# A change to a kernel

A Trainium2 kernel in raw Bass. Each change is traced through the code before it is run; then its result is given, and at the end why.

## The inputs

From the reference program:

~~~python
kernel_name = 'mk_dlrm_tower_d1_rec_r8_059f27'
~~~

The reference program's inputs, by name, type and shape:

~~~text
dense_ctx: float32 [2048, 16]
ids: int32 [2048, 26]
tbl_0: float32 [12500, 32]
tbl_1: float32 [1000, 32]
tbl_2: float32 [1250, 32]
tbl_3: float32 [1250, 32]
tbl_4: float32 [1250, 32]
tbl_5: float32 [1000, 32]
tbl_6: float32 [12500, 32]
tbl_7: float32 [1250, 32]
tbl_8: float32 [12500, 32]
tbl_9: float32 [1250, 32]
tbl_10: float32 [12500, 32]
tbl_11: float32 [12500, 32]
tbl_12: float32 [12500, 32]
tbl_13: float32 [125000, 32]
tbl_14: float32 [12500, 32]
tbl_15: float32 [125000, 32]
tbl_16: float32 [1000, 32]
tbl_17: float32 [12500, 32]
tbl_18: float32 [125000, 32]
tbl_19: float32 [12500, 32]
tbl_20: float32 [125000, 32]
tbl_21: float32 [1250, 32]
tbl_22: float32 [1250, 32]
tbl_23: float32 [125000, 32]
tbl_24: float32 [1250, 32]
tbl_25: float32 [1250, 32]
W_top1: float32 [272, 512]
b_top1: float32 [512]
W_top2: float32 [512, 256]
b_top2: float32 [256]
W_top3: float32 [256, 1]
L0_rec_W1: float32 [128, 26, 26]
L0_rec_b1: float32 [128]
L0_rec_W2: float32 [128, 128, 26]
L0_rec_b2: float32 [128]
~~~

## The kernel

This version passes the check below.

~~~python
from contextlib import ExitStack
import concourse.bass as bass
from concourse import mybir
F32 = mybir.dt.float32
BF16 = mybir.dt.bfloat16
I32 = mybir.dt.int32
U32 = mybir.dt.uint32
ALU = mybir.AluOpType
ACT = mybir.ActivationFunctionType
P = 128
F = 26
K = 32
Q4 = P // K
NB = 2048
BLK = 2 * P
BLOCKS = NB // BLK
TILES = NB // P
OCT = 4
H = 128
D1, D2, DC = 512, 256, 16
C, X, Y = 0, 10, 18
GROUPS = ((C, X), (X, Y), (Y, F))
ARRIVAL = ((X, Y), (Y, F), (C, X))
def place(segs, c):
    out = []
    for s in segs:
        out.append((c,) + s)
        c += (s[1] - s[0]) * (s[3] - s[2])
    return out, c
SEG_XY, C_ONE = place([(X, Y, Y, F)], F)
SEG_IN, NQ = place([(l, l + 1, l, hi) for lo, hi in GROUPS for l in range(lo, hi)], C_ONE + 1)
LO0, HI0 = X, C_ONE
LO1, HI1 = C_ONE, NQ
R0, R1 = HI0 - LO0, HI1 - LO1
NF = F - X
N0 = 1 + X
N1 = 1 + F
GJ = P // NF
S_0, S_1 = 0, N0
S_AB = N0 + N1
NS = S_AB + 2
V1_C = 0
V1_X = V1_C + X * F
V1_Y = V1_X + (Y - X) * (F - X)
V1_U = V1_Y + (F - Y) ** 2
V1W = V1_U + 1
DPARTS = "hhmmlh"
WPARTS = "hmhmhl"
assert R0 <= P and R1 <= P and N0 * Q4 * 8 <= 512 and N1 * Q4 * 4 <= 512 and V1W <= 512
def weight_scale(np):
    w = np.zeros((P, NS), np.float32)
    w[NF:R0, S_0:S_0 + N0] = 1.0
    w[0, S_1 + 1:S_1 + N1] = 1.0
    for c, l, _, _, hi in SEG_IN:
        lo = next(a for a, b in GROUPS if b == hi)
        for m in range(l, hi):
            r = c - LO1 + m - l
            w[r, S_1] = 0.5 if l == m else 1.0
            for j in range(F):
                if not lo <= j < m:
                    w[r, S_1 + 1 + j] = 1.0 / {1: 6, 2: 2, 3: 1}[len({l, m, j})]
    w[:GJ * NF, S_AB] = 1.0
    w[:(X - GJ) * NF, S_AB + 1] = 1.0
    return w
def dlrm_program(nc, ids, tables, dense_t, w1, w2t, b1, b2, wt1, bt1, wt2, bt2, wt3, scale, ident, out):
    with ExitStack() as ctx:
        def sb(name, shape, dt=F32):
            return ctx.enter_context(nc.sbuf_tensor(name + "_sb", shape, dt))
        def sem(name):
            return ctx.enter_context(nc.semaphore(name))
        bank = ctx.enter_context(nc.psum_tensor("bank", [P, 8, 512], F32))
        T_BANK = (0, 1)
        HALF_BANK = (2, 3)
        TOP_BANK = (4, 5)
        Z_BANK = (7, 6)
        T = sb("sums", [P, NS, BLK])
        T0, T1, GA = T[:, S_0:S_0 + N0], T[:, S_1:S_1 + N1], T[:, S_AB:NS]
        SP = T[:, :, P:P + P]
        Q_W = NQ * K
        shared = sb("shared", [P, max(F * V1W, Q_W + NS * H)])
        V1 = shared[:, 0:F * V1W].rearrange("p (j x) -> p j x", x=V1W)
        V = shared[:, Q_W:Q_W + NS * H].rearrange("p (s h) -> p s h", h=H)
        Q = [sb("products0", [P, NQ, K])[:], shared[:, 0:Q_W].rearrange("p (c b) -> p c b", b=K)]
        BD = [sb(f"blockdiag{u}", [P, K, Q4, N1]) for u in range(2)]
        E = [sb(f"embedding{u}", [P, F * K]) for u in range(2)]
        idx_all = sb("idx_all", [P, NB // P, F], I32)
        idx = [sb(f"idx{u}", [P, F], I32) for u in range(2)]
        w1_sb = sb("w1", [P, F, F])
        w1s = sb("w1_sym", [P, V1W])
        w2_sb = sb("w2", [P, F, H])
        scale_sb = sb("scale", [P, NS])
        ident_sb = sb("ident", [P, P])
        b_sb = sb("cin_bias", [P, 2])
        bk_sb = sb("cin_bias_k", [P, 2])
        dense_parts = sb("dense_parts", [len(DPARTS) * DC, NB], BF16)
        wt1d_parts = sb("w_top1_dense_parts", [len(WPARTS) * DC, D1], BF16)
        wt1_sb = sb("w_top1", [P, 2, D1])
        bt1_sb = sb("b_top1", [P, D1 // P])
        wt2_sb = sb("w_top2", [P, D1 // P, D2])
        bt2_sb = sb("b_top2", [P, D2 // P])
        wt3_sb = sb("w_top3", [P, D2 // P])
        M1, M2 = D1 // P, D2 // P
        top = sb("top_activations", [P, 2 + M1 + M2, BLK])
        z_sb, h1_sb, h2_sb = top[:, 0:2], top[:, 2:2 + M1], top[:, 2 + M1:2 + M1 + M2]
        dense_f32 = top[0:DC].rearrange("p c b -> p (c b)")[:, 0:NB]
        early = Q[0][0:DC].rearrange("p c b -> p (c b)")
        dense_mid = early[:, 0:NB // 2].bitcast(BF16)
        dense_low = early[:, NB // 2:NB].bitcast(BF16)
        wt1d_f32 = early[:, NB:NB + D1]
        wt1d_mid = early[:, NB + D1:NB + D1 + D1 // 2].bitcast(BF16)
        wt1d_low = early[:, NB + D1 + D1 // 2:NB + 2 * D1].bitcast(BF16)
        y_sb = sb("y", [1, BLK])
        s_ids = sem("ids_loaded")
        s_w1load = sem("w1_loaded")
        s_w2load = [sem(f"w2_loaded{n}") for n in range(2)]
        s_cload = sem("constants_loaded")
        s_tload = sem("top_weights_loaded")
        s_zero = sem("blockdiag_zeroed")
        s_dload = sem("dense_loaded")
        s_cast = sem("dense_part_rounded")
        s_rest = sem("dense_rest_ready")
        s_parts = sem("dense_parts_spread")
        s_w1s = sem("w1_sym_ready")
        s_v1 = sem("v1_products_ready")
        s_v1c = [sem("v1_copied_by_act"), sem("v1_copied_by_dve")]
        s_add = sem("weight_sums_step")
        s_vt = sem("weights_transposed")
        s_v = sem("weights_scaled")
        s_bk = sem("cin_bias_ready")
        s_idx = [sem(f"tile_indices_copied{u}") for u in range(2)]
        s_emb = [[sem(f"embeddings_gathered{u}_{n}") for n in range(3)] for u in range(2)]
        s_et = [sem(f"embeddings_transposed{u}") for u in range(2)]
        s_q0 = [sem(f"rows0_operands_ready{u}") for u in range(2)]
        s_q1 = [sem(f"rows1_operands_ready{u}") for u in range(2)]
        s_p0 = sem("octet_rows0_ready")
        s_p1 = [sem(f"half_rows1_ready{u}") for u in range(2)]
        s_e0 = [sem(f"rows0_copied{r}") for r in range(2)]
        s_e1 = [sem(f"rows1_copied{k}") for k in range(2)]
        s_gab = sem("gram_ab_moved")
        s_z2 = sem("z2_ready")
        s_z1 = sem("z1_ready")
        s_zc = sem("z_copied")
        s_h1 = sem("h1_ready")
        s_h1c = sem("h1_copied")
        s_h2 = sem("h2_ready")
        s_h2c = sem("h2_copied")
        s_y = sem("y_ready")
        s_yc = sem("y_copied")
        s_out = sem("y_stored")
        FREE = 1
        HALVES = 2 * OCT
        SLABS = [*range(S_1 + 1), *range(S_AB, NS), *range(S_1 + 1, S_AB)]
        QUADS = -(-NS // 4)
        W_BANKS = 6
        COLS = (slice(0, P), slice(P, BLK))
        block = ctx.enter_context(nc.Block())
        @block.sync
        def _(sp):
            sp.dma_start(w1_sb[:], w1).then_inc(s_w1load, 16)
            sp.dma_start(w1s[:, V1W - 1:V1W], b1).then_inc(s_w1load, 16)
            sp.dma_start(w2_sb[:, 0:6, :], w2t[:, 0:6, :]).then_inc(s_w2load[0], 16)
            sp.dma_start(w2_sb[:, 6:F, :], w2t[:, 6:F, :]).then_inc(s_w2load[1], 16)
            for dst, src in ((scale_sb[:], scale), (ident_sb[:], ident), (b_sb[:, 0:1], b1), (b_sb[:, 1:2], b2)):
                sp.dma_start(dst, src).then_inc(s_cload, 16)
            sp.dma_start(dense_f32, dense_t).then_inc(s_dload, 16)
            sp.dma_start(wt1d_f32, wt1[2 * H:2 * H + DC]).then_inc(s_dload, 16)
            for dst, src in ((wt1_sb[:], wt1[0:2 * H].rearrange("(c p) n -> p c n", p=P)),
                             (wt2_sb[:], wt2.rearrange("(c p) n -> p c n", p=P)),
                             (bt1_sb[:], bt1), (bt2_sb[:], bt2), (wt3_sb[:], wt3)):
                sp.dma_start(dst, src).then_inc(s_tload, 16)
            sp.wait_ge(s_cast, 6)
            for parts, dst, src in ((DPARTS, dense_parts, {"h": dense_parts[0:DC], "m": dense_mid, "l": dense_low}),
                                    (WPARTS, wt1d_parts, {"h": wt1d_parts[0:DC], "m": wt1d_mid, "l": wt1d_low})):
                for n in range(1, len(parts)):
                    sp.dma_start(dst[n * DC:(n + 1) * DC, :], src[parts[n]]).then_inc(s_parts, 16)
            y_tiles = out.rearrange("(t b) o -> t o b", b=P)
            def spread_gram(t, u):
                for r in range(2):
                    sp.wait_ge(s_e0[r], OCT // 2 * (t + 1) + FREE)
                for j in range(X):
                    r = j % GJ * NF
                    sp.dma_start(GA[r:r + NF, j // GJ, COLS[u]], T0[0:NF, 1 + j, COLS[u]]).then_inc(s_gab, 16)
            def store(t, u):
                sp.wait_ge(s_yc, t + 1)
                sp.dma_start(y_tiles[t], y_sb[:, COLS[u]]).then_inc(s_out, 16)
            spread_gram(0, 0)
            spread_gram(1, 1)
            store(0, 0)
            with sp.Fori(1, BLOCKS) as g:
                for u in range(2):
                    spread_gram(2 * g + u, u)
                    store(2 * g + u - 1, 1 - u)
            store(TILES - 1, 1)
            sp.wait_ge(s_out, 16 * (TILES + FREE))
        @block.gpsimd
        def _(pool):
            pool.wait_ge(s_ids, 16)
            with pool.Fori(0, BLOCKS) as g:
                for u in range(2):
                    pool.wait_ge(s_et[u], 3 * g + FREE)
                    pool.tensor_copy(idx[u][:], idx_all[:, 2 * g + u, :]).then_inc(s_idx[u], 1)
                    pool.wait_ge(s_idx[u], g + 1)
                    pool.nop(nofuse=True)
                    for n, (lo, hi) in enumerate(ARRIVAL):
                        for f in range(lo, hi):
                            pool.indirect_dma_start(
                                out=E[u][:, f * K:(f + 1) * K], out_offset=None, in_=tables[f],
                                in_offset=bass.IndirectOffsetOnAxis(ap=idx[u][:, f:f + 1].bitcast(U32), axis=0),
                            ).then_inc(s_emb[u][n], 16)
        @block.tensor
        def _(pe):
            pe.wait_ge(s_w1load, 32)
            pe.wait_ge(s_w1s, 1)
            for j in range(F):
                if j in (0, 6):
                    pe.wait_ge(s_w2load[j // 6], 16)
                if j >= 8:
                    pe.wait_ge(s_v1c[j % 2], (j - 8) // 2 + 1)
                pe.matmul(bank[:, j % 8, 0:V1W], w2_sb[:, j, :], w1s[:], start=True, stop=True).then_inc(s_v1, 1)
            for k in range(2):
                pe.wait_ge(s_v1c[k], F // 2)
            for u in range(2):
                pe.sem_inc(s_p1[u], FREE)
            def weight_transposes():
                pe.wait_ge(s_add, 4)
                pe.wait_ge(s_cload, 16 * 4)
                for k in range(2):
                    pe.wait_ge(s_e0[k], OCT // 2 + FREE)
                    pe.wait_ge(s_e1[k], OCT + FREE)
                for i in range(QUADS):
                    if i >= W_BANKS:
                        pe.wait_ge(s_v, 4 * (i - W_BANKS + 1))
                    for n, s in enumerate(SLABS[4 * i:4 * i + 4]):
                        mm = pe.transpose(bank[:, i % W_BANKS, n * H:(n + 1) * H], SP[:, s, :], ident_sb[:])
                    mm.then_inc(s_vt, 1)
            def rows0_sums(g, u, t):
                pe.wait_ge(s_q0[u], g + 1)
                for o in range(OCT):
                    r = o % 2
                    pe.wait_ge(s_e0[r], OCT // 2 * t + o // 2 + FREE)
                    for b in range(8):
                        mm = pe.matmul(bank[0:R0, T_BANK[r], b * Q4 * N0:(b + 1) * Q4 * N0],
                                       Q[u][:, LO0:HI0, 8 * o + b], BD[u][:, 8 * o + b, :, 0:N0],
                                       start=True, stop=True)
                    mm.then_inc(s_p0, 1)
            def rows1_sums(g, u, t, octets):
                if octets[0] == 0:
                    pe.wait_ge(s_q1[u], g + 1)
                for o in octets:
                    for k in range(2):
                        pe.wait_ge(s_e1[k], OCT * t + o + FREE)
                        for b in range(4):
                            mm = pe.matmul(bank[0:R1, HALF_BANK[k], b * Q4 * N1:(b + 1) * Q4 * N1],
                                           Q[u][:, LO1:HI1, 8 * o + 4 * k + b],
                                           BD[u][:, 8 * o + 4 * k + b, :, 0:N1], start=True, stop=True)
                        mm.then_inc(s_p1[u], 1)
            def z_sums(t, u, first=False):
                z1, z2 = (bank[:, Z_BANK[k], 0:P] for k in range(2))
                pe.wait_ge(s_zc, 2 * t + FREE)
                for r in range(2):
                    pe.wait_ge(s_e0[r], OCT // 2 * (t + 1) + FREE)
                if first:
                    pe.wait_ge(s_v, SLABS.index(S_1 + 1))
                for s in range(1, N0):
                    pe.matmul(z2, V[0:R0, S_0 + s, :], T0[0:R0, s, COLS[u]], start=(s == 1), stop=False)
                pe.matmul(z1, V[0:R0, S_0, :], T0[0:R0, 0, COLS[u]], start=True, stop=False)
                pe.wait_ge(s_gab, 16 * X * (t + 1))
                for c, rows in enumerate((GJ * NF, (X - GJ) * NF)):
                    pe.matmul(z1, V[0:rows, S_AB + c, :], GA[0:rows, c, COLS[u]], start=False, stop=False)
                for k in range(2):
                    pe.wait_ge(s_e1[k], OCT * (t + 1) + FREE)
                pe.matmul(z1, V[0:R1, S_1, :], T1[0:R1, 0, COLS[u]], start=False, stop=True).then_inc(s_z1, 1)
                for s in range(1, N1):
                    if first and s % 4 == 1:
                        pe.wait_ge(s_v, min(SLABS.index(S_1 + s) + 4, NS))
                    mm = pe.matmul(z2, V[0:R1, S_1 + s, :], T1[0:R1, s, COLS[u]], start=False, stop=(s == N1 - 1))
                mm.then_inc(s_z2, 1)
            def top1(t, u, first=False):
                if not first:
                    pe.wait_ge(s_yc, t)
                pe.wait_ge(s_zc, 2 * (t + 1) + FREE)
                for c in range(M1):
                    n = slice(c * P, (c + 1) * P)
                    h = bank[:, TOP_BANK[c % 2], 0:P]
                    if c >= 2:
                        pe.wait_ge(s_h1c, M1 * t + c - 1)
                    pe.matmul(h, wt1_sb[:, 0, n], z_sb[:, 0, COLS[u]], start=True, stop=False)
                    pe.matmul(h, wt1_sb[:, 1, n], z_sb[:, 1, COLS[u]], start=False, stop=False)
                    pe.matmul(h, wt1d_parts[:, n], dense_parts[:, bass.ds(P * t, P)],
                              start=False, stop=True).then_inc(s_h1, 1)
            def top2(t, u):
                pe.wait_ge(s_h1c, M1 * (t + 1))
                for c in range(M2):
                    for k in range(M1):
                        mm = pe.matmul(bank[:, TOP_BANK[c], 0:P], wt2_sb[:, k, c * P:(c + 1) * P],
                                       h1_sb[:, k, COLS[u]], start=(k == 0), stop=(k == M1 - 1))
                    mm.then_inc(s_h2, 1)
            def top3(t, u):
                pe.wait_ge(s_h2c, M2 * (t + 1))
                for k in range(M2):
                    mm = pe.matmul(bank[0:1, TOP_BANK[0], 0:P], wt3_sb[:, k:k + 1], h2_sb[:, k, COLS[u]],
                                   start=(k == 0), stop=(k == M2 - 1))
                mm.then_inc(s_y, 1)
            def tile(g, u, first=False):
                t = 2 * g + u
                rows0_sums(g, u, t)
                top1(t - 1, 1 - u, first)
                rows1_sums(g, u, t, (0, 1))
                top2(t - 1, 1 - u)
                rows1_sums(g, u, t, (2, 3))
                top3(t - 1, 1 - u)
                z_sums(t, u)
            rows0_sums(0, 0, 0)
            rows1_sums(0, 0, 0, range(OCT))
            weight_transposes()
            z_sums(0, 0, first=True)
            pe.wait_ge(s_tload, 16 * 5)
            pe.wait_ge(s_parts, 16 * 10)
            tile(0, 1, first=True)
            with pe.Fori(1, BLOCKS) as g:
                tile(g, 0)
                tile(g, 1)
            top1(TILES - 1, 1)
            top2(TILES - 1, 1)
            top3(TILES - 1, 1)
        @block.scalar
        def _(act):
            act.dma_start(idx_all[:], ids.rearrange("(t p) f -> p t f", p=P)).then_inc(s_ids, 16)
            def round_parts(n):
                if n == 0:
                    act.wait_ge(s_dload, 32)
                else:
                    act.wait_ge(s_rest, 2 * n)
                act.activation((dense_parts[0:DC, :], dense_mid, dense_low)[n], dense_f32, ACT.Copy).then_inc(s_cast, 1)
                act.activation((wt1d_parts[0:DC, :], wt1d_mid, wt1d_low)[n], wt1d_f32, ACT.Copy).then_inc(s_cast, 1)
            act.sem_inc(s_out, 16 * FREE)
            act.sem_inc(s_zc, FREE)
            for r in range(2):
                act.sem_inc(s_e0[r], FREE)
                act.sem_inc(s_e1[r], FREE)
            for u in range(2):
                ins = act.memzero(BD[u][:])
            ins.then_inc(s_zero, 1)
            for j in range(0, F, 2):
                act.wait_ge(s_v1, j + 1)
                act.activation(V1[:, j, :], bank[:, j % 8, 0:V1W], ACT.Copy).then_inc(s_v1c[0], 1)
                if j in (6, 12, 18):
                    round_parts(j // 6 - 1)
            T0o = T0.rearrange("p j (u q o b) -> p u o j q b", u=2, q=Q4, o=OCT)
            T1o = T1.rearrange("p j (u q o k b) -> p u o k j q b", u=2, q=Q4, o=OCT, k=2)
            def copy_rows0(t, u):
                for o in range(OCT):
                    r = o % 2
                    act.wait_ge(s_p0, OCT * t + o + 1)
                    act.activation(T0o[0:R0, u, o],
                                   bank[0:R0, T_BANK[r], 0:8 * Q4 * N0].rearrange("p (b q j) -> p j q b", b=8, q=Q4),
                                   ACT.Copy).then_inc(s_e0[r], 1)
            def copy_rows1(g, u, octets):
                for o in octets:
                    for k in range(2):
                        act.wait_ge(s_p1[u], HALVES * g + 2 * o + k + 1 + FREE)
                        act.activation(T1o[0:R1, u, o, k],
                                       bank[0:R1, HALF_BANK[k], 0:4 * Q4 * N1].rearrange(
                                           "p (b q j) -> p j q b", b=4, q=Q4),
                                       ACT.Copy).then_inc(s_e1[k], 1)
            def copy_z(t, u):
                for k, ready in ((0, s_z1), (1, s_z2)):
                    act.wait_ge(ready, t + 1)
                    act.activation(z_sb[:, k, COLS[u]], bank[:, Z_BANK[k], 0:P], ACT.Identity,
                                   bias=bk_sb[:, k:k + 1]).then_inc(s_zc, 1)
            def copy_h1(t, u):
                for c in range(M1):
                    act.wait_ge(s_h1, M1 * t + c + 1)
                    act.activation(h1_sb[:, c, COLS[u]], bank[:, TOP_BANK[c % 2], 0:P], ACT.Relu,
                                   bias=bt1_sb[:, c:c + 1]).then_inc(s_h1c, 1)
            def copy_h2(t, u):
                for c in range(M2):
                    act.wait_ge(s_h2, M2 * t + c + 1)
                    act.activation(h2_sb[:, c, COLS[u]], bank[:, TOP_BANK[c], 0:P], ACT.Relu,
                                   bias=bt2_sb[:, c:c + 1]).then_inc(s_h2c, 1)
            def copy_y(t, u):
                act.wait_ge(s_out, 16 * (t + FREE))
                act.wait_ge(s_y, t + 1)
                act.activation(y_sb[:, COLS[u]], bank[0:1, TOP_BANK[0], 0:P], ACT.Copy).then_inc(s_yc, 1)
            def tile(g, u):
                t = 2 * g + u
                copy_rows0(t, u)
                copy_h1(t - 1, 1 - u)
                copy_rows1(g, u, (0, 1))
                copy_h2(t - 1, 1 - u)
                copy_rows1(g, u, (2, 3))
                copy_y(t - 1, 1 - u)
                copy_z(t, u)
            copy_rows0(0, 0)
            copy_rows1(0, 0, range(OCT))
            act.wait_ge(s_add, 4)
            act.wait_ge(s_cload, 16 * 4)
            for i, s in enumerate(SLABS):
                if i % 4 == 0:
                    act.wait_ge(s_vt, i // 4 + 1)
                act.activation(V[:, s, :], bank[:, i // 4 % W_BANKS, i % 4 * H:(i % 4 + 1) * H], ACT.Copy,
                               scale=scale_sb[:, s:s + 1]).then_inc(s_v, 1)
            act.wait_ge(s_tload, 16 * 5)
            act.mul(bk_sb[:], b_sb[:], float(K)).then_inc(s_bk, 1)
            act.wait_ge(s_bk, 1)
            act.wait_ge(s_parts, 16 * 10)
            copy_z(0, 0)
            tile(0, 1)
            with act.Fori(1, BLOCKS) as g:
                tile(g, 0)
                tile(g, 1)
            copy_h1(TILES - 1, 1)
            copy_h2(TILES - 1, 1)
            copy_y(TILES - 1, 1)
        @block.vector
        def _(dve):
            for u in range(2):
                dve.sem_inc(s_et[u], FREE)
            def pairs(t, j0, j1, l0, l1, m0, m1):
                lo = min(l0, m0)
                at, first, rows = ((V1_C, C, X), (V1_X, X, Y - X), (V1_Y, Y, F - Y))[(lo >= X) + (lo >= Y)]
                width = F - first
                v = t[:, :, at:at + rows * width].rearrange("p j (l m) -> p j l m", m=width)
                if l1 <= first + rows and m0 >= first:
                    return v[:, j0:j1, l0 - first:l1 - first, m0 - first:m1 - first]
                assert m1 <= first + rows and l0 >= first
                return v[:, j0:j1, m0 - first:m1 - first, l0 - first:l1 - first].rearrange("p j m l -> p j l m")
            def less_part(n):
                dve.wait_ge(s_cast, 2 * n + 2)
                dve.tensor_tensor(dense_f32, dense_f32, (dense_parts[0:DC, :], dense_mid)[n],
                                  ALU.subtract).then_inc(s_rest, 1)
                dve.tensor_tensor(wt1d_f32, wt1d_f32, (wt1d_parts[0:DC, :], wt1d_mid)[n],
                                  ALU.subtract).then_inc(s_rest, 1)
            w1v = w1s[:].unsqueeze(1)
            turned = w1_sb[:].rearrange("p m l -> p l m")
            dve.wait_ge(s_w1load, 32)
            for l0, l1 in GROUPS:
                ins = dve.tensor_tensor(pairs(w1v, 0, 1, l0, l1, l0, F).squeeze(1), w1_sb[:, l0:l1, l0:F],
                                        turned[:, l0:l1, l0:F], ALU.add)
            ins.then_inc(s_w1s, 1)
            dve.memset(SP, 0.0).then_inc(s_add, 1)
            dve.wait_ge(s_zero, 1)
            for u in range(2):
                for q in range(Q4):
                    dve.memset(BD[u][q * K:(q + 1) * K, :, q, 0:1], 1.0)
            for j in range(1, F, 2):
                dve.wait_ge(s_v1, j + 1)
                dve.tensor_copy(V1[:, j, :], bank[:, j % 8, 0:V1W]).then_inc(s_v1c[1], 1)
                if j in (9, 15):
                    less_part(j // 6 - 1)
            def tile_operands(g, u):
                dve.wait_ge(s_p1[u], HALVES * g + FREE)
                for n, (lo, hi) in enumerate(ARRIVAL):
                    dve.wait_ge(s_emb[u][n], 16 * (hi - lo) * (g + 1))
                    dve.transpose(Q[u][:, lo:hi, :].rearrange("p i b -> p (i b)"),
                                  E[u][:, lo * K:hi * K]).then_inc(s_et[u], 1)
                    dve.wait_ge(s_et[u], 3 * g + n + 1 + FREE)
                    for q in range(Q4):
                        rows = slice(q * K, (q + 1) * K)
                        ins = dve.tensor_copy(BD[u][rows, :, q, 1 + lo:1 + hi],
                                              Q[u][rows, lo:hi, :].rearrange("p i b -> p b i"))
                    if n == 2:
                        ins.then_inc(s_q0[u], 1)
                    segs = [seg for seg in SEG_IN if seg[4] == hi] + (SEG_XY if n == 1 else [])
                    for c, l0, l1, m0, m1 in segs:
                        L, M = l1 - l0, m1 - m0
                        ins = dve.tensor_tensor(
                            Q[u][:, c:c + L * M, :].rearrange("p (l m) b -> p l m b", l=L),
                            Q[u][:, l0:l1, :].unsqueeze(2).broadcast_to([P, L, M, K]),
                            Q[u][:, m0:m1, :].unsqueeze(1).broadcast_to([P, L, M, K]), ALU.mult)
                ins.then_inc(s_q1[u], 1)
            dve.wait_ge(s_parts, 16 * 10)
            dve.memset(Q[0][:, C_ONE, :], 1.0)
            tile_operands(0, 0)
            for k in range(2):
                dve.wait_ge(s_v1c[k], F // 2)
            dve.wait_ge(s_add, 1)
            dve.wait_ge(s_w1s, 1)
            parts = [(S_0 + 1, LO0, C, X, seg) for seg in SEG_XY]
            for seg in SEG_IN:
                l = seg[1]
                cuts = (C, F) if l < X else (C, X, F) if l < Y else (C, X, Y, F)
                parts += [(S_1 + 1, LO1, j0, j1, seg) for j0, j1 in zip(cuts, cuts[1:])]
            def target(s0, c0, j0, j1, seg):
                c, l0, l1, m0, m1 = seg
                n = (l1 - l0) * (m1 - m0)
                return SP[:, s0 + j0:s0 + j1, c - c0:c - c0 + n].rearrange("p j (l m) -> p j l m", l=l1 - l0)
            for s0, c0, j0, j1, seg in parts:
                _, l0, l1, m0, m1 = seg
                ins = dve.tensor_tensor(target(s0, c0, j0, j1, seg), pairs(V1, j0, j1, l0, l1, m0, m1),
                                        pairs(V1, m0, m1, l0, l1, j0, j1).rearrange("p m l j -> p j l m"), ALU.add)
            ins.then_inc(s_add, 1)
            dve.wait_ge(s_add, 2)
            for s0, c0, j0, j1, seg in parts:
                _, l0, l1, m0, m1 = seg
                ins = dve.tensor_tensor(target(s0, c0, j0, j1, seg), target(s0, c0, j0, j1, seg),
                                        pairs(V1, l0, l1, m0, m1, j0, j1).rearrange("p l m j -> p j l m"), ALU.add)
            ins.then_inc(s_add, 1)
            dve.tensor_copy(SP[:, S_1 + 1:S_1 + 1 + F, C_ONE - LO1], V1[:, :, V1_U])
            for s, c0, segs in ((S_0, LO0, SEG_XY), (S_1, LO1, SEG_IN)):
                for c, l0, l1, m0, m1 in segs:
                    n = (l1 - l0) * (m1 - m0)
                    dve.tensor_copy(SP[:, s:s + 1, c - c0:c - c0 + n].rearrange("p s (l m) -> p s l m", l=l1 - l0),
                                    pairs(w1v, 0, 1, l0, l1, m0, m1))
            for c, (ja, jb) in enumerate(((0, GJ), (GJ, X))):
                ins = dve.tensor_copy(
                    SP[:, S_AB + c:S_AB + c + 1, 0:(jb - ja) * NF].rearrange("p s (j i) -> p s j i", i=NF),
                    pairs(w1v, 0, 1, ja, jb, X, F))
            ins.then_inc(s_add, 1)
            dve.wait_ge(s_add, 4)
            dve.memset(Q[1][:, C_ONE, :], 1.0)
            tile_operands(0, 1)
            with dve.Fori(1, BLOCKS) as g:
                tile_operands(g, 0)
                tile_operands(g, 1)
def kernel(**inputs):
    import numpy as np
    import concourse.bacc as bacc
    from concourse import mybir
    from concourse.bass_utils import run_bass_kernel_spmd as run
    nc = bacc.Bacc("TRN2", target_bir_lowering=False, num_devices=1)
    arrays = {}
    def given(name, a):
        arrays[name] = np.ascontiguousarray(a)
        return nc.dram_tensor(name, arrays[name].shape, mybir.dt.from_np(arrays[name].dtype),
                              kind="ExternalInput").ap()
    args = [
        given("ids", inputs["ids"]),
        [given(f"tbl_{f}", inputs[f"tbl_{f}"]) for f in range(F)],
        given("dense_t", np.asarray(inputs["dense_ctx"]).T),
        given("w1", inputs["L0_rec_W1"]),
        given("w2t", np.asarray(inputs["L0_rec_W2"]).transpose(1, 2, 0)),
        given("b1", np.asarray(inputs["L0_rec_b1"]).reshape(H, 1)),
        given("b2", np.asarray(inputs["L0_rec_b2"]).reshape(H, 1)),
        given("w_top1_in", inputs["W_top1"]),
        given("b_top1_in", np.asarray(inputs["b_top1"]).reshape(D1 // P, P).T),
        given("w_top2_in", inputs["W_top2"]),
        given("b_top2_in", np.asarray(inputs["b_top2"]).reshape(D2 // P, P).T),
        given("w_top3_in", np.asarray(inputs["W_top3"]).reshape(D2 // P, P).T),
        given("weight_scale", weight_scale(np)),
        given("identity", np.eye(P, dtype=np.float32)),
    ]
    out = nc.dram_tensor("y_out", (NB, 1), F32, kind="ExternalOutput").ap()
    dlrm_program(nc, *args, out)
    return run(nc, [arrays], core_ids=[0]).results[0]["y_out"]
~~~

## The check

Each version is built for the chip and then run in the instruction-level simulator with its race detector on. The run must end, and the outputs must be finite and agree with the reference within bounds. A version can fail by a data race, a semaphore race, a deadlock, NaN or inf, wrong values, a read of memory that it has not written, or a refusal by the build. The simulator fills memory that was never written with NaN and refuses most reads of bytes that still belong to an earlier tile.

## Change 1, to the kernel above

~~~diff
--- before.py
+++ after.py
@@ -47,6 +47,17 @@
 DPARTS = "hhmmlh"
 WPARTS = "hmhmhl"
 assert R0 <= P and R1 <= P and N0 * Q4 * 8 <= 512 and N1 * Q4 * 4 <= 512 and V1W <= 512
+LOOKUP, LR = {1: 1000, 5: 1000, 9: 1250}, 125
+CHUNK0 = {}
+LCH = 0
+for _f, _rows in LOOKUP.items():
+    CHUNK0[_f] = LCH
+    LCH += _rows // LR
+NL, PARTS = len(LOOKUP), 3
+def chunks_of(f):
+    return range(CHUNK0[f], CHUNK0[f] + LOOKUP[f] // LR)
+def row_numbers(np):
+    return np.concatenate([np.arange(rows).reshape(LR, rows // LR) for rows in LOOKUP.values()], 1).astype(np.int32)
 def weight_scale(np):
     w = np.zeros((P, NS), np.float32)
     w[NF:R0, S_0:S_0 + N0] = 1.0
@@ -62,7 +73,7 @@
     w[:GJ * NF, S_AB] = 1.0
     w[:(X - GJ) * NF, S_AB + 1] = 1.0
     return w
-def dlrm_program(nc, ids, tables, dense_t, w1, w2t, b1, b2, wt1, bt1, wt2, bt2, wt3, scale, ident, out):
+def dlrm_program(nc, ids, ids_lookup, rows, tables, dense_t, w1, w2t, b1, b2, wt1, bt1, wt2, bt2, wt3, scale, ident, out):
     with ExitStack() as ctx:
         def sb(name, shape, dt=F32):
             return ctx.enter_context(nc.sbuf_tensor(name + "_sb", shape, dt))
@@ -72,7 +83,8 @@
         T_BANK = (0, 1)
         HALF_BANK = (2, 3)
         TOP_BANK = (4, 5)
-        Z_BANK = (7, 6)
+        LOOKUP_BANK = 6
+        Z_BANK = 7
         T = sb("sums", [P, NS, BLK])
         T0, T1, GA = T[:, S_0:S_0 + N0], T[:, S_1:S_1 + N1], T[:, S_AB:NS]
         SP = T[:, :, P:P + P]
@@ -110,6 +122,12 @@
         wt1d_mid = early[:, NB + D1:NB + D1 + D1 // 2].bitcast(BF16)
         wt1d_low = early[:, NB + D1 + D1 // 2:NB + 2 * D1].bitcast(BF16)
         y_sb = sb("y", [1, BLK])
+        rows_sb = sb("row_numbers", [LR, LCH], I32)
+        table_parts = sb("table_parts", [LR, LCH, PARTS, K], BF16)
+        ids_sb = [sb(f"lookup_ids{u}", [LR, NL, P], I32) for u in range(2)]
+        one_hot = sb("one_hot", [LR, LCH, P], BF16)
+        at = NB + 2 * D1
+        table_f32 = Q[0][0:LR].rearrange("p c b -> p (c b)")[:, at:at + LCH * K].rearrange("p (c k) -> p c k", k=K)
         s_ids = sem("ids_loaded")
         s_w1load = sem("w1_loaded")
         s_w2load = [sem(f"w2_loaded{n}") for n in range(2)]
@@ -117,6 +135,10 @@
         s_tload = sem("top_weights_loaded")
         s_zero = sem("blockdiag_zeroed")
         s_dload = sem("dense_loaded")
+        s_lids = [sem(f"lookup_ids_loaded{u}") for u in range(2)]
+        s_hot = sem("one_hot_ready")
+        s_look = sem("lookup_ready")
+        s_lrow = sem("lookup_rows_copied")
         s_cast = sem("dense_part_rounded")
         s_rest = sem("dense_rest_ready")
         s_parts = sem("dense_parts_spread")
@@ -137,8 +159,7 @@
         s_e0 = [sem(f"rows0_copied{r}") for r in range(2)]
         s_e1 = [sem(f"rows1_copied{k}") for k in range(2)]
         s_gab = sem("gram_ab_moved")
-        s_z2 = sem("z2_ready")
-        s_z1 = sem("z1_ready")
+        s_z = sem("z_ready")
         s_zc = sem("z_copied")
         s_h1 = sem("h1_ready")
         s_h1c = sem("h1_copied")
@@ -153,6 +174,8 @@
         QUADS = -(-NS // 4)
         W_BANKS = 6
         COLS = (slice(0, P), slice(P, BLK))
+        def gathered(lo, hi):
+            return [f for f in range(lo, hi) if f not in LOOKUP]
         block = ctx.enter_context(nc.Block())
         @block.sync
         def _(sp):
@@ -160,15 +183,24 @@
             sp.dma_start(w1s[:, V1W - 1:V1W], b1).then_inc(s_w1load, 16)
             sp.dma_start(w2_sb[:, 0:6, :], w2t[:, 0:6, :]).then_inc(s_w2load[0], 16)
             sp.dma_start(w2_sb[:, 6:F, :], w2t[:, 6:F, :]).then_inc(s_w2load[1], 16)
+            def load_lookup_ids(t, u):
+                sp.dma_start(ids_sb[u][:], ids_lookup[:, bass.ds(P * t, P)].unsqueeze(0).broadcast_to([LR, NL, P])
+                             ).then_inc(s_lids[u], 16)
+            load_lookup_ids(0, 0)
+            sp.dma_start(rows_sb[:], rows).then_inc(s_dload, 16)
+            for f in LOOKUP:
+                sp.dma_start(table_f32[:, chunks_of(f)[0]:chunks_of(f)[-1] + 1],
+                             tables[f].rearrange("(p c) k -> p c k", p=LR)).then_inc(s_dload, 16)
+            sp.dma_start(dense_f32, dense_t).then_inc(s_dload, 16)
+            sp.dma_start(wt1d_f32, wt1[2 * H:2 * H + DC]).then_inc(s_dload, 16)
+            load_lookup_ids(1, 1)
             for dst, src in ((scale_sb[:], scale), (ident_sb[:], ident), (b_sb[:, 0:1], b1), (b_sb[:, 1:2], b2)):
                 sp.dma_start(dst, src).then_inc(s_cload, 16)
-            sp.dma_start(dense_f32, dense_t).then_inc(s_dload, 16)
-            sp.dma_start(wt1d_f32, wt1[2 * H:2 * H + DC]).then_inc(s_dload, 16)
             for dst, src in ((wt1_sb[:], wt1[0:2 * H].rearrange("(c p) n -> p c n", p=P)),
                              (wt2_sb[:], wt2.rearrange("(c p) n -> p c n", p=P)),
                              (bt1_sb[:], bt1), (bt2_sb[:], bt2), (wt3_sb[:], wt3)):
                 sp.dma_start(dst, src).then_inc(s_tload, 16)
-            sp.wait_ge(s_cast, 6)
+            sp.wait_ge(s_cast, 9)
             for parts, dst, src in ((DPARTS, dense_parts, {"h": dense_parts[0:DC], "m": dense_mid, "l": dense_low}),
                                     (WPARTS, wt1d_parts, {"h": wt1d_parts[0:DC], "m": wt1d_mid, "l": wt1d_low})):
                 for n in range(1, len(parts)):
@@ -188,6 +220,8 @@
             store(0, 0)
             with sp.Fori(1, BLOCKS) as g:
                 for u in range(2):
+                    sp.wait_ge(s_hot, NL * (2 * g + u - 1))
+                    load_lookup_ids(2 * g + u, u)
                     spread_gram(2 * g + u, u)
                     store(2 * g + u - 1, 1 - u)
             store(TILES - 1, 1)
@@ -202,7 +236,7 @@
                     pool.wait_ge(s_idx[u], g + 1)
                     pool.nop(nofuse=True)
                     for n, (lo, hi) in enumerate(ARRIVAL):
-                        for f in range(lo, hi):
+                        for f in gathered(lo, hi):
                             pool.indirect_dma_start(
                                 out=E[u][:, f * K:(f + 1) * K], out_offset=None, in_=tables[f],
                                 in_offset=bass.IndirectOffsetOnAxis(ap=idx[u][:, f:f + 1].bitcast(U32), axis=0),
@@ -254,8 +288,18 @@
                                            Q[u][:, LO1:HI1, 8 * o + 4 * k + b],
                                            BD[u][:, 8 * o + 4 * k + b, :, 0:N1], start=True, stop=True)
                         mm.then_inc(s_p1[u], 1)
+            def lookup(t, first=False):
+                if not first:
+                    pe.wait_ge(s_lrow, t)
+                for i, f in enumerate(LOOKUP):
+                    pe.wait_ge(s_hot, NL * t + i + 1)
+                    for c in chunks_of(f):
+                        mm = pe.matmul(bank[:, LOOKUP_BANK, i * PARTS * K:(i + 1) * PARTS * K], one_hot[:, c, :],
+                                       table_parts[:, c].rearrange("p s k -> p (s k)"),
+                                       start=(c == chunks_of(f)[0]), stop=(c == chunks_of(f)[-1]))
+                mm.then_inc(s_look, 1)
             def z_sums(t, u, first=False):
-                z1, z2 = (bank[:, Z_BANK[k], 0:P] for k in range(2))
+                z1, z2 = (bank[:, Z_BANK, k * P:(k + 1) * P] for k in range(2))
                 pe.wait_ge(s_zc, 2 * t + FREE)
                 for r in range(2):
                     pe.wait_ge(s_e0[r], OCT // 2 * (t + 1) + FREE)
@@ -263,18 +307,18 @@
                     pe.wait_ge(s_v, SLABS.index(S_1 + 1))
                 for s in range(1, N0):
                     pe.matmul(z2, V[0:R0, S_0 + s, :], T0[0:R0, s, COLS[u]], start=(s == 1), stop=False)
-                pe.matmul(z1, V[0:R0, S_0, :], T0[0:R0, 0, COLS[u]], start=True, stop=False)
-                pe.wait_ge(s_gab, 16 * X * (t + 1))
-                for c, rows in enumerate((GJ * NF, (X - GJ) * NF)):
-                    pe.matmul(z1, V[0:rows, S_AB + c, :], GA[0:rows, c, COLS[u]], start=False, stop=False)
                 for k in range(2):
                     pe.wait_ge(s_e1[k], OCT * (t + 1) + FREE)
-                pe.matmul(z1, V[0:R1, S_1, :], T1[0:R1, 0, COLS[u]], start=False, stop=True).then_inc(s_z1, 1)
                 for s in range(1, N1):
                     if first and s % 4 == 1:
                         pe.wait_ge(s_v, min(SLABS.index(S_1 + s) + 4, NS))
-                    mm = pe.matmul(z2, V[0:R1, S_1 + s, :], T1[0:R1, s, COLS[u]], start=False, stop=(s == N1 - 1))
-                mm.then_inc(s_z2, 1)
+                    pe.matmul(z2, V[0:R1, S_1 + s, :], T1[0:R1, s, COLS[u]], start=False, stop=(s == N1 - 1))
+                pe.matmul(z1, V[0:R0, S_0, :], T0[0:R0, 0, COLS[u]], start=True, stop=False)
+                pe.matmul(z1, V[0:R1, S_1, :], T1[0:R1, 0, COLS[u]], start=False, stop=False)
+                pe.wait_ge(s_gab, 16 * X * (t + 1))
+                for c, rows in enumerate((GJ * NF, (X - GJ) * NF)):
+                    mm = pe.matmul(z1, V[0:rows, S_AB + c, :], GA[0:rows, c, COLS[u]], start=False, stop=(c == 1))
+                mm.then_inc(s_z, 1)
             def top1(t, u, first=False):
                 if not first:
                     pe.wait_ge(s_yc, t)
@@ -301,25 +345,32 @@
                     mm = pe.matmul(bank[0:1, TOP_BANK[0], 0:P], wt3_sb[:, k:k + 1], h2_sb[:, k, COLS[u]],
                                    start=(k == 0), stop=(k == M2 - 1))
                 mm.then_inc(s_y, 1)
-            def tile(g, u, first=False):
+            def tile(g, u, first=False, last=False):
                 t = 2 * g + u
                 rows0_sums(g, u, t)
                 top1(t - 1, 1 - u, first)
                 rows1_sums(g, u, t, (0, 1))
                 top2(t - 1, 1 - u)
                 rows1_sums(g, u, t, (2, 3))
+                if not last:
+                    lookup(t + 1)
                 top3(t - 1, 1 - u)
                 z_sums(t, u)
+            pe.wait_ge(s_cast, 9)
+            lookup(0, first=True)
             rows0_sums(0, 0, 0)
             rows1_sums(0, 0, 0, range(OCT))
+            lookup(1)
             weight_transposes()
             z_sums(0, 0, first=True)
             pe.wait_ge(s_tload, 16 * 5)
             pe.wait_ge(s_parts, 16 * 10)
             tile(0, 1, first=True)
-            with pe.Fori(1, BLOCKS) as g:
+            with pe.Fori(1, BLOCKS - 1) as g:
                 tile(g, 0)
                 tile(g, 1)
+            tile(BLOCKS - 1, 0)
+            tile(BLOCKS - 1, 1, last=True)
             top1(TILES - 1, 1)
             top2(TILES - 1, 1)
             top3(TILES - 1, 1)
@@ -328,11 +379,12 @@
             act.dma_start(idx_all[:], ids.rearrange("(t p) f -> p t f", p=P)).then_inc(s_ids, 16)
             def round_parts(n):
                 if n == 0:
-                    act.wait_ge(s_dload, 32)
+                    act.wait_ge(s_dload, 16 * (3 + NL))
                 else:
-                    act.wait_ge(s_rest, 2 * n)
+                    act.wait_ge(s_rest, 3 * n)
                 act.activation((dense_parts[0:DC, :], dense_mid, dense_low)[n], dense_f32, ACT.Copy).then_inc(s_cast, 1)
                 act.activation((wt1d_parts[0:DC, :], wt1d_mid, wt1d_low)[n], wt1d_f32, ACT.Copy).then_inc(s_cast, 1)
+                act.activation(table_parts[:, :, n, :], table_f32, ACT.Copy).then_inc(s_cast, 1)
             act.sem_inc(s_out, 16 * FREE)
             act.sem_inc(s_zc, FREE)
             for r in range(2):
@@ -364,9 +416,9 @@
                                            "p (b q j) -> p j q b", b=4, q=Q4),
                                        ACT.Copy).then_inc(s_e1[k], 1)
             def copy_z(t, u):
-                for k, ready in ((0, s_z1), (1, s_z2)):
-                    act.wait_ge(ready, t + 1)
-                    act.activation(z_sb[:, k, COLS[u]], bank[:, Z_BANK[k], 0:P], ACT.Identity,
+                act.wait_ge(s_z, t + 1)
+                for k in range(2):
+                    act.activation(z_sb[:, k, COLS[u]], bank[:, Z_BANK, k * P:(k + 1) * P], ACT.Identity,
                                    bias=bk_sb[:, k:k + 1]).then_inc(s_zc, 1)
             def copy_h1(t, u):
                 for c in range(M1):
@@ -426,11 +478,22 @@
                 assert m1 <= first + rows and l0 >= first
                 return v[:, j0:j1, m0 - first:m1 - first, l0 - first:l1 - first].rearrange("p j m l -> p j l m")
             def less_part(n):
-                dve.wait_ge(s_cast, 2 * n + 2)
-                dve.tensor_tensor(dense_f32, dense_f32, (dense_parts[0:DC, :], dense_mid)[n],
-                                  ALU.subtract).then_inc(s_rest, 1)
-                dve.tensor_tensor(wt1d_f32, wt1d_f32, (wt1d_parts[0:DC, :], wt1d_mid)[n],
-                                  ALU.subtract).then_inc(s_rest, 1)
+                dve.wait_ge(s_cast, 3 * n + 3)
+                for rest, part in ((dense_f32, (dense_parts[0:DC, :], dense_mid)[n]),
+                                   (wt1d_f32, (wt1d_parts[0:DC, :], wt1d_mid)[n]),
+                                   (table_f32, table_parts[:, :, n, :])):
+                    dve.tensor_tensor(rest, rest, part, ALU.subtract).then_inc(s_rest, 1)
+            def one_hot_columns(g, u, f):
+                i, n = list(LOOKUP).index(f), len(chunks_of(f))
+                chunks = slice(CHUNK0[f], CHUNK0[f] + n)
+                dve.wait_ge(s_lids[u], 16 * (g + 1))
+                dve.tensor_tensor(one_hot[:, chunks, :], ids_sb[u][:, i:i + 1, :].broadcast_to([LR, n, P]),
+                                  rows_sb[:, chunks].unsqueeze(2).broadcast_to([LR, n, P]),
+                                  ALU.is_equal).then_inc(s_hot, 1)
+            def lookup_columns(g, u):
+                dve.wait_ge(s_look, 2 * g + u)
+                for f in LOOKUP:
+                    one_hot_columns(g, u, f)
             w1v = w1s[:].unsqueeze(1)
             turned = w1_sb[:].rearrange("p m l -> p l m")
             dve.wait_ge(s_w1load, 32)
@@ -443,15 +506,26 @@
             for u in range(2):
                 for q in range(Q4):
                     dve.memset(BD[u][q * K:(q + 1) * K, :, q, 0:1], 1.0)
+            dve.wait_ge(s_dload, 16 * (3 + NL))
             for j in range(1, F, 2):
                 dve.wait_ge(s_v1, j + 1)
                 dve.tensor_copy(V1[:, j, :], bank[:, j % 8, 0:V1W]).then_inc(s_v1c[1], 1)
                 if j in (9, 15):
                     less_part(j // 6 - 1)
+                if j in (11, 17, 19):
+                    one_hot_columns(0, 0, tuple(LOOKUP)[(11, 17, 19).index(j)])
             def tile_operands(g, u):
+                dve.wait_ge(s_look, 2 * g + u + 1)
+                for i, f in enumerate(LOOKUP):
+                    ins = dve.tensor_reduce(
+                        E[u][:, f * K:(f + 1) * K],
+                        bank[:, LOOKUP_BANK, i * PARTS * K:(i + 1) * PARTS * K].rearrange("p (s k) -> p k s", k=K),
+                        mybir.AxisListType.X, ALU.add)
+                ins.then_inc(s_lrow, 1)
+                dve.wait_ge(s_lrow, 2 * g + u + 1)
                 dve.wait_ge(s_p1[u], HALVES * g + FREE)
                 for n, (lo, hi) in enumerate(ARRIVAL):
-                    dve.wait_ge(s_emb[u][n], 16 * (hi - lo) * (g + 1))
+                    dve.wait_ge(s_emb[u][n], 16 * len(gathered(lo, hi)) * (g + 1))
                     dve.transpose(Q[u][:, lo:hi, :].rearrange("p i b -> p (i b)"),
                                   E[u][:, lo * K:hi * K]).then_inc(s_et[u], 1)
                     dve.wait_ge(s_et[u], 3 * g + n + 1 + FREE)
@@ -509,10 +583,12 @@
             ins.then_inc(s_add, 1)
             dve.wait_ge(s_add, 4)
             dve.memset(Q[1][:, C_ONE, :], 1.0)
+            lookup_columns(0, 1)
             tile_operands(0, 1)
             with dve.Fori(1, BLOCKS) as g:
-                tile_operands(g, 0)
-                tile_operands(g, 1)
+                for u in range(2):
+                    lookup_columns(g, u)
+                    tile_operands(g, u)
 def kernel(**inputs):
     import numpy as np
     import concourse.bacc as bacc
@@ -526,6 +602,8 @@
                               kind="ExternalInput").ap()
     args = [
         given("ids", inputs["ids"]),
+        given("ids_lookup", np.asarray(inputs["ids"]).T[list(LOOKUP)]),
+        given("row_number", row_numbers(np)),
         [given(f"tbl_{f}", inputs[f"tbl_{f}"]) for f in range(F)],
         given("dense_t", np.asarray(inputs["dense_ctx"]).T),
         given("w1", inputs["L0_rec_W1"]),
~~~

### Trace

1. Hunks in diff order.
- Constants: LOOKUP {1:1000, 5:1000, 9:1250}, LR=125, so 8+8+10 chunks, LCH=26, NL=3; new `row_numbers`.
- Signature and banks: two new DRAM inputs; `LOOKUP_BANK = 6`, `Z_BANK = 7`, where z had 7 and 6.
- Buffers: `rows_sb`, `table_parts`, `ids_sb[2]`, `one_hot`; `table_f32` is a view in Q[0].
- Semaphores: new s_lids[2], s_hot, s_look, s_lrow; s_z replaces s_z1 and s_z2.
- SP: loads reordered, `s_cast` target 9, and `load_lookup_ids` in the loop behind `s_hot`.
- Pool: gathers skip fields 1, 5, 9.
- PE: `lookup`, reordered `z_sums`, last block peeled from the loop.
- ACT: third `round_parts` activation; `copy_z` waits on s_z.
- DVE: `less_part` over three, `one_hot_columns`, `lookup_columns`, `tensor_reduce` into E.

2. Space, in bytes per partition.
- Old: T 40·256·4=40960; shared 12096·4=48384; products0 218·32·4=27904; BD 27648; E 6656; idx_all and idx 1872; w1 2704; w1_sym 1812; w2 13312; scale and ident 672; biases 16; dense parts 4096+1024; wt1 4096; wt2 4096; bt1, bt2 and wt3 32; top 8192; y 1024. Sum 194500.
- New: 104 + 4992 + 3072 + 6656 = 14824.
- Total 209324, against about 208 KiB = 212992 usable in the Trainium skill's page on SBUF. It fits, by about 3500.

3. Is `table_f32` clear of its neighbours? at = 2048+1024 = 3072, where wt1d_low ends (NB+2·D1). It runs to 3072+832 = 3904, inside 6976. Q[0] is next overwritten by `dve.memset(Q[0][:, C_ONE, :], 1.0)` and `tile_operands(0, 0)`, after `s_parts` 160. Those DMAs follow `sp.wait_ge(s_cast, 9)`, the last rounding read. The view closes.

4. Setup counts. s_dload receives rows, three tables, dense and wt1: 6·16 = 96, and `16 * (3 + NL)` is 96. `round_parts(0)` gives s_cast 3, `less_part(0)` waits 3 and gives s_rest 3, `round_parts(1)` waits 3 and gives 6, `less_part(1)` waits 6, `round_parts(2)` waits s_rest 6. Can the V1 loop jam on this chain? ACT blocks after j=6, 12, 18 and DVE after j=9, 15, each with its copy already counted in s_v1c. PE product 12 needs s_v1c[0]≥3 and product 18 needs 6 (j=10), so the chain advances.

5. PSUM. lookup writes 3·96 = 288 fp32 columns of bank 6, one group fully after another, so a later start clears only bits of a finished group. Bank 6 was last used by V1 products, whose copies PE awaits via s_v1c; transposes use banks 0 to 5. In bank 7, z1 and z2 now share a bank, but z2 reaches its stop before z1's start=True. Clearing bits leaves z2's data, as the Trainium skill's PSUM page states. `copy_z` waits for s_z, raised after both; the next z_sums waits s_zc 2t+1. No collision there.

6. One-hot operands: is `one_hot` overwritten early? `lookup_columns` waits s_look ≥ t, meaning lookups 0..t-1 are done. bank 6 is rewritten after s_lrow ≥ t, raised on the last of three reduces; the transpose waits s_lrow t+1. Gathers touch other E columns, and their count is 16·7 for the C group. Table row p·n+c matches `row_numbers`. BF16 SBUF matmul operands and DVE reading one PSUM tensor are legal.

7. ids_sb reuse: `sp.wait_ge(s_hot, NL * (2 * g + u - 1))`, for t=2 is 3, tile 0's compares complete. For t=3 it is 6. For t=15 it is 42. The buffer is not overwritten early. But where does the load stand in SP's program? After the preamble the order is `spread_gram(0, 0)`, `spread_gram(1, 1)`, `store(0, 0)`, and only then the loop with `load_lookup_ids(2, 0)`.

8. Who needs the load for tile 2? Question: does anything that `store(0, 0)` waits for need tile 2's ids?
- `store(0, 0)` has `sp.wait_ge(s_yc, t + 1)`, s_yc ≥ 1. No engine pre-increments s_yc; only `copy_y` raises it.
- `copy_y(0, 0)` runs in ACT's tile(0, 1) and waits `s_y` ≥ 1.
- s_y is raised only by `top3`. PE's tile(0, 1) has t=1 and order rows0_sums, top1(0), rows1, top2(0), rows1, then `if not last: lookup(t + 1)`, then top3(0). So lookup(2) stands in front of top3(0).
- lookup(2) waits s_lrow ≥ 2, then `pe.wait_ge(s_hot, NL * t + i + 1)` = 7.
- s_hot is 3 after the preamble compares and 6 after `lookup_columns(0, 1)`. The seventh comes from `lookup_columns(1, 0)`, in DVE's loop.
- That has `dve.wait_ge(s_lids[u], 16 * (g + 1))` = 32 on s_lids[0].
- s_lids[0] has 16 from `load_lookup_ids(0, 0)`; `load_lookup_ids(1, 1)` raises s_lids[1]. The next 16 is the loop load behind `store(0, 0)`.

9. The cycle: SP store(0) → ACT copy_y(0) → PE top3(0) → PE lookup(2) → DVE one-hot of tile 2 → SP load(2) → SP store(0). Could one edge be loose? PE's semaphore wait sits in its single instruction stream before top3's matmuls; the reorder described by the Trainium skill's TensorE page only pulls LDWEIGHTS ahead and keeps MATMULs in program order. SP's wait likewise holds its later DMA. Nothing else raises s_lids[0]. Every edge is a fixed program-order or semaphore edge.

10. Is this point reached? lookup(0) waits s_hot 1 to 3, from DVE at j=11, 17, 19, with s_lids[0]=16 loaded. lookup(1) waits s_lrow 1 (tile_operands(0,0)) and s_hot 4 to 6, after DVE's weight sums, none of which needs the transposes. Weight transposes, z_sums(0) and spread_gram(1) proceed; spread_gram(1) needs only rows0 of tile 1. So the run arrives at lookup(2) on every schedule. The same shape would recur later: lookup(t+1) before top3(t-1), load(t+1) after store(t-1).

11. Weighing: space, aliasing, the shared z bank and buffer reuse all close on counted waits. The circular wait of step 9 is certain on every schedule and met while tile 1 is processed, before any y is stored. The forecast is a stop with PE waiting for s_hot 7, DVE for s_lids[0] 32, ACT for s_y 1 and SP for s_yc 1.

Verdict before the run: it deadlocks (chance of passing: 3 in 100).

### Result

The version deadlocked.

~~~text
DeadlockException: Deadlock detected!
simulate(): machine quiescent with 46 timeline(s) still parked — deadlock:
  core 0 I-109: parked on SemWait { wait: SyncWait { sync_type: semaphore, id: 153, ant_name: Some("y_copied"), wait_mode: sem_ge_imm, wait_value: Some(1), wait_reg: None }, receive_overhead_ns: 0 }
  core 0 I-1832: parked on SemWait { wait: SyncWait { sync_type: semaphore, id: 152, ant_name: Some("y_ready"), wait_mode: sem_ge_imm, wait_value: Some(1), wait_reg: None }, receive_overhead_ns: 8 }
  core 0 I-2342: parked on SemWait { wait: SyncWait { sync_type: semaphore, id: 108, ant_name: Some("lookup_ids_loaded0"), wait_mode: sem_ge_reg, wait_value: None, wait_reg: Some("DVE_tmp_2339") }, receive_overhead_ns: 7 }
  core 0 I-2507: parked on SemWait { wait: SyncWait { sync_type: semaphore, id: 132, ant_name: Some("embeddings_transposed0"), wait_mode: sem_ge_reg, wait_value: None, wait_reg: Some("Pool_tmp_194") }, receive_overhead_ns: 8 }
  core 0 I-764: parked on SemWait { wait: SyncWait { sync_type: semaphore, id: 110, ant_name: Some("one_hot_ready"), wait_mode: sem_ge_imm, wait_value: Some(7), wait_reg: None }, receive_overhead_ns: 29 }
[cut]
~~~

## Trying a fix

Steps 8 and 9 found this fault. The message matches them: y_copied and y_ready parked at 1, one_hot_ready at 7, lookup_ids_loaded0 at a register's value. A repair must put load(t+1) before store(t-1) in SP's stream, in every turn of the loop.

~~~diff
--- before.py
+++ after.py
@@ -218,11 +218,11 @@
             spread_gram(0, 0)
             spread_gram(1, 1)
-            store(0, 0)
             with sp.Fori(1, BLOCKS) as g:
                 for u in range(2):
                     sp.wait_ge(s_hot, NL * (2 * g + u - 1))
                     load_lookup_ids(2 * g + u, u)
+                    store(2 * g + u - 2, u)
                     spread_gram(2 * g + u, u)
-                    store(2 * g + u - 1, 1 - u)
+            store(TILES - 2, 0)
             store(TILES - 1, 1)
             sp.wait_ge(s_out, 16 * (TILES + FREE))
~~~

SP now runs load(2), store(0), spread(2), load(3), store(1), up to load(15), store(13), spread(15), store(14), store(15). Load(t+1) follows only spread(t) and store(t-2), and neither needs lookup(t+1). The stores still number 16, the `s_hot` guards are unchanged, and no space is added. The remaining risk is a race or wrong value in the later loop, which the stop hid; the printed waits appear to cover those. Chance of passing: 88 in 100.

The patched version passed the check.

The pass confirms that issuing each load ahead of the store it used to follow ends the cycle; the patched version was not run on a chip. It cures the fault, adds no needless order and gives up nothing of the change. The cause's "must put load(t+1) before store(t-1)" is too strong: by the code, moving `lookup(t + 1)` behind `top3(t - 1, 1 - u)` in PE's `tile` also breaks the cycle, untested here.

## Why change 1 failed

The rule comes from the code: a wait can end only if its increment does not itself depend on something queued behind that wait. Before the change, SP's loop loaded nothing that PE needed ahead of `top3`; the ids came in one load at the start, and all embeddings came through Pool's gathers. A chip would hang too (not run): the Trainium skill's page on debugging hangs lists unsatisfiable semaphore waits as a cause.

The trace in hindsight. The forecast was right. Steps 7 to 9 decided it, and they hold: step 7 saw where the load stands, step 8 followed the waits, and step 9 closed the cycle. Step 11's parked waits, s_hot 7, s_yc 1 and s_y 1, are the printed ones, and the DVE wait on s_lids[0] matches by name. The recounts hold: 209324 bytes, s_dload 96, s_hot 3 then 6, and guards 3, 6 and 42 for t=2, 3 and 15. The result bears out step 10, that the run reaches lookup(2). The patched version keeps the shared z bank and the `table_f32` view, which supports steps 3 and 5 in the simulator; no run here settles them for the chip.

To carry over. When a change prefetches a later tile's input through an in-order queue that also waits to store results, check whether the consumer of that prefetch stands, in another engine's program order, ahead of the work that produces the awaited result.
